# A change to a kernel

A Trainium2 kernel in raw Bass. Each change is traced through the code before it is run; then its result is given, and at the end why.

## The inputs

From the reference program:

~~~python
kernel_name = 'mk_vit_tower_d2_tok_img768_r4_2e4bf3'
~~~

The reference program's inputs, by name, type and shape:

~~~text
x: float32 [16, 3, 96, 96]
L0_tok_ln1_g: float32 [768]
L0_tok_ln1_b: float32 [768]
L0_tok_W_lin: float32 [768, 192]
L0_tok_b_lin: float32 [192]
L0_tok_ln2_g: float32 [192]
L0_tok_ln2_b: float32 [192]
L0_tok_pos_embedding: float32 [1, 37, 192]
L0_tok_cls_token: float32 [1, 1, 192]
L0_attn_W_in: float32 [192, 768]
L0_attn_W_x: float32 [384, 128]
L0_attn_W_dt: float32 [384, 384]
L0_attn_b_dt: float32 [384]
L0_attn_A_log: float32 [64]
L0_attn_D: float32 [384]
L0_attn_W_out: float32 [384, 192]
L0_ffn_gate_weight: float32 [8, 192]
L0_ffn_w1: float32 [8, 192, 768]
L0_ffn_b1: float32 [8, 768]
L0_ffn_w2: float32 [8, 768, 192]
L0_ffn_b2: float32 [8, 192]
L1_attn_w_qkv: float32 [192, 576]
L1_attn_w_out: float32 [192, 192]
L1_attn_b_out: float32 [192]
L1_attn_ln_g: float32 [192]
L1_attn_ln_b: float32 [192]
L1_ffn_Wg: float32 [192, 8]
L1_ffn_W1: float32 [8, 192, 384]
L1_ffn_b1: float32 [8, 384]
L1_ffn_W2: float32 [8, 384, 192]
L1_ffn_b2: float32 [8, 192]
~~~

## The kernel

This version passes the check below. Parts that the changes do not touch are left out, as marked.

~~~python
from contextlib import ExitStack
import concourse.bass as bass
from concourse import mybir
ALU = mybir.AluOpType
ACT = mybir.ActivationFunctionType
F32 = mybir.dt.float32
FR = mybir.dt.float32r
BF16 = mybir.dt.bfloat16
I32 = mybir.dt.int32
AX_X = mybir.AxisListType.X
B, CH, IMG, PATCH = 16, 3, 96, 16
G = IMG // PATCH
N = G * G
T = N + 1
TOK = B * T
# ... lines 16 to 22 left out
E = 8
# ... lines 24 to 73 left out
def build_tower(nc, A, out):
    with ExitStack() as whole:
# ... lines 76 to 99 left out
        build_moe(nc, A, sem, sb_in, bank, locals(), layer=0)
        build_attention(nc, A, sem, sb_in, bank, locals())
        build_moe(nc, A, sem, sb_in, bank, locals(), layer=1, out=out)
# ... lines 103 to 918 left out
def build_moe(nc, A, sem, sb_in, bank, g, layer, out=None):
# ... lines 920 to 922 left out
    tag = f"moe{layer}"
    H = (H0, H1)[layer]
    MC = H // 128
    row_b1 = (ROW_B0, ROW_B1)[layer]
    gelu = (ACT.Gelu_apprx_tanh, ACT.Gelu)[layer]
    W1, W2, b2_d = ((A["L0_ffn_w1"], A["L0_ffn_w2"], A["L0_ffn_b2"]),
                    (A["L1_ffn_W1"], A["L1_ffn_W2"], A["L1_ffn_b2"]))[layer]
# ... lines 930 to 932 left out
    with ExitStack() as ctx:
# ... lines 934 to 941 left out
        x_lo = sb("x_lo", [128, 2, TOK], FR)
# ... lines 943 to 958 left out
        s_pad = sem(f"{tag}_padded")
# ... lines 960 to 972 left out
        s_acc = sem(f"{tag}_accumulated")
        s_fin = sem(f"{tag}_sum_transposed")
        s_lg = sem(f"{tag}_logits")
        s_ch = sem(f"{tag}_chain")
        s_ei = sem(f"{tag}_exp_in")
        s_ex = sem(f"{tag}_exp")
        s_g = sem(f"{tag}_gates")
        s_gp = sem(f"{tag}_gates_transposed")
        s_o = sem(f"{tag}_stored")
        L = dict(g["norm"], base=(LN_MOE0, LN_MOE1)[layer])
        WAYS, ROUNDS = 8, 10
        if layer == 0:
            s_ct = sem(f"{tag}_counted")
            s_tt = sem(f"{tag}_total")
            s_sT = sem(f"{tag}_scores_ready")
            s_sTp = sem(f"{tag}_scores_transposed")
            s_oi = sem(f"{tag}_offset_in")
            s_of = sem(f"{tag}_offset")
            tri = sb("tri", [E, E])
            scT = sb("scT", [E, TPAD])
            eq = sb("eq", [E, TOK])
            pre = sb("pre", [E, TOK])
            ones_r = sb("ones_r", [E, TOK])
            cnt = sb("cnt", [128, WAYS], BF16)
            ones_b = sb("ones_b", [128, 128], BF16)
            thr = sb("thr", [128, 1])
            cand = sb("cand", [128, WAYS], I32)
            sel = sb("sel", [128, WAYS])
            digit = sb("digit", [128, WAYS])
            digits = sb("digits", [128, ROUNDS, WAYS], I32)
            above = sb("above", [128, WAYS, TT5 * E])
            need = sb("need", [128, 1])
            lim = sb("lim", [E, 1])
        else:
            w_g = sb("w_g", [P, K, E])
            s_wg = sem("w_g_loaded")
            s_gd = sem(f"{tag}_gates_copied")
            em = sb("em", [128, TT5, E])
            key = sb("key", [128, TT5, E])
            oh = [sb(f"oh_{n}", [128, TT5, E]) for n in range(2)]
            top = [sb(f"top_{n}", [128, TT5]) for n in range(2)]
            pr = [sb(f"pr_{n}", [128, TT5]) for n in range(2)]
            fin = sb("fin", [128, TT5, D])
        with nc.Block() as block:
            @block.sync
            def _(sp):
                def load1(e, s):
                    sp.dma_start(w1[s][:, 0, :], W1[bass.ds(e, 1), 0:128, :].rearrange("a p d -> p (a d)")).then_inc(s_w1[s], 16)
                    for at in (0, 64):
                        sp.dma_start(w1[s][at:at + 64, 1, :],
                                     W1[bass.ds(e, 1), 128:D, :].rearrange("a p d -> p (a d)")).then_inc(s_w1[s], 16)
                def load2(e, s):
                    sp.dma_start(w2[s][:, :, :], W2[bass.ds(e, 1)].rearrange("a (m p) d -> p (a m) d", p=128)).then_inc(s_w2[s], 16)
                if layer == 1:
                    sp.dma_start(w_g[:, :, :], A["L1_ffn_Wg"].rearrange("(k p) e -> p k e", p=P)).then_inc(s_wg, 16)
                sp.dma_start(b2[:, :], b2_d).then_inc(s_b2, 16)
                for s in range(2):
                    load1(s, s)
                    load2(s, s)
                for s in range(2):
                    sp.wait_ge(s_sp1, s + 1)
                    load1(s + 2, s)
                with sp.Fori(1, E // 2 - 1) as i:
                    for s in range(2):
                        sp.wait_ge(s_sp2, 2 * i + s - 1)
                        load2(2 * i + s, s)
                        sp.wait_ge(s_sp1, 2 * i + s + 1)
                        load1(2 * i + s + 2, s)
                for e in range(E - 2, E):
                    sp.wait_ge(s_sp2, e - 1)
                    load2(e, e % 2)
                if layer == 1:
                    ov = out.rearrange("b t d -> (b t) d")
                    sp.wait_ge(s_fin, TT5 + TT5)
                    sp.dma_start(ov[0:512].rearrange("(i p) d -> p i d", p=128), fin[:, 0:4, :]).then_inc(s_o, 16)
                    sp.dma_start(ov[512:TOK], fin[0:LAST, 4, :]).then_inc(s_o, 16)
                    sp.wait_ge(s_o, 32)
            @block.gpsimd
            def _(pool):
                pool.memset(xn[:, :, TOK:TPAD], 0.0).then_inc(s_pad, 1)
                pool.memset(valid[:, 0:1], 1.0).then_inc(s_pad, 1)
# ... lines 1054 to 1059 stand in the diff
                if layer == 0:
                    for j in range(WAYS):
                        pool.memset(digit[:, j:j + 1], float(j)).then_inc(s_pad, 1)
                    pool.memset(scT[:, :], 0.0).then_inc(s_pad, 1)
                    pool.memset(ones_r[:, :], 1.0).then_inc(s_pad, 1)
                    pool.memset(ones_b[:, :], 1.0).then_inc(s_pad, 1)
                    pool.memset(cnt[:, :], 0.0).then_inc(s_pad, 1)
                    pool.memset(gT[:, :], 0.0).then_inc(s_pad, 1)
                    pool.affine_select(out=tri[:, :], in_=ones[0:E, 0:E], compare_op=ALU.is_ge, fill=0.0,
                                       base=-1, pattern=[[1, E]], channel_multiplier=-1).then_inc(s_pad, 1)
                else:
                    for e in range(E):
                        pool.memset(em[:, :, e:e + 1], float(e - E)).then_inc(s_pad, 1)
                for s in range(2):
                    pool.wait_ge(s_w1[s], 48)
                    pool.wait_ge(s_whi, s + 1)
                    pool.tensor_tensor(w1_p[s][1][:, :], w1[s][:, 0, :], w1_p[s][0][:, 0, :].bitcast(F32),
                                       ALU.subtract).then_inc(s_spa, 1)
                    pool.wait_ge(s_spa, s + 1)
                    up = w1_p[s][0][64:128, 1, :]
                    pool.tensor_tensor(up, w1[s][64:128, 1, :], up.bitcast(F32), ALU.subtract).then_inc(s_sp1, 1)
                    pool.wait_ge(s_sp1, s + 1)
                for s in range(2):
                    pool.wait_ge(s_w2[s], 16)
                    pool.wait_ge(s_whi, 2 + s + 1)
                    pool.tensor_tensor(w2_p[s][1][:, :, :], w2[s][:, :, :], w2_p[s][0][:, :, :].bitcast(F32),
                                       ALU.subtract).then_inc(s_sp2, 1)
                def expert(e, s, opening=False):
                    for m in range(MC):
                        if m == 0 and not opening:
                            pool.wait_ge(s_m2, NB2 * (e - 1))
                        pool.wait_ge(s_hhi, MC * e + m + 1)
                        pool.tensor_tensor(hid_p[s][1][:, m, :], hid[(s * MC + m) % 3][:, :],
                                           hid_p[s][0][:, m, :].bitcast(F32), ALU.subtract).then_inc(s_hlo, 1)
                expert(0, 0, opening=True)
                expert(1, 1, opening=True)
# ... lines 1096 to 1102 stand in the diff
                pe.wait_ge(L["out"], L["base"] + 2)
                pe.wait_ge(s_pad, n_pad)
                wg = w_g if layer == 1 else V[:, ROW_GW:ROW_GW + K * E].rearrange("p (e k) -> p k e", k=K)
                def logits():
                    if layer == 1:
                        pe.wait_ge(s_wg, 16)
                    for i in range(TT5):
                        for k in range(K):
                            mm = pe.matmul(bank(7)[:, i * E:(i + 1) * E], xn[:, k, i * 128:(i + 1) * 128], wg[:, k, :],
                                           start=(k == 0), stop=(k == K - 1))
                    mm.then_inc(s_lg, 1)
                logits()
                def total(n):
                    pe.wait_ge(s_ct, n + 1)
                    pe.matmul(bank(7)[:, 64:64 + WAYS], ones_b[:, :], cnt[:, :], start=True, stop=True).then_inc(s_tt, 1)
                def product1(e, s, turn, opening=False, between=None):
                    pe.wait_ge(s_sp1, e + 1)
                    for m in range(MC):
                        if not (opening and e == 0 and m < 2):
                            pe.wait_ge(s_hid, MC * e + m - 1)
                        for p, (a, b) in enumerate(HALVES):
                            c = slice(m * 128, (m + 1) * 128)
# ... lines 1125 to 1131 stand in the diff
                        if between:
                            between()
                def product2(e, s, turn, opening=False, between=None):
                    pe.wait_ge(s_sp2, e + 1)
                    pe.wait_ge(s_hlo, MC * (e + 1))
                    for j in range(NB2):
                        if not opening:
                            pe.wait_ge(s_acc, NB2 * e - NB2 + j + 1)
                        for i in range(2 * j, min(2 * j + 2, TT5)):
                            c = min(128, TOK - i * 128)
                            n = 0
                            for m in range(MC):
                                for hi, wi in PASSES:
                                    mm = pe.matmul(bank(4 + j)[0:c, (i % 2) * D:(i % 2 + 1) * D],
                                                   hid_p[s][hi][:, m, i * 128:i * 128 + c], w2_p[s][wi][:, m, :],
                                                   start=(n == 0), stop=(n == 3 * MC - 1))
                                    n += 1
                            if i == min(2 * j + 1, TT5 - 1):
                                mm.then_inc(s_m2, 1)
                            if between:
                                between()
                def turn_scores():
                    pe.wait_ge(s_sT, 1)
                    for i in range(TT5):
                        t = pe.transpose(bank(5, 2)[0:E, i * 128:(i + 1) * 128], sc[:, i, :], ident[:, :])
                    t.then_inc(s_sTp, 1)
                def offset():
                    pe.wait_ge(s_oi, 1)
                    pe.matmul(bank(7)[0:E, 80:81], tri[:, :], pre[:, TOK - 1:TOK], start=True, stop=True).then_inc(s_of, 1)
                def turn_gates():
                    pe.wait_ge(s_g, 1)
                    for i in range(TT5):
                        t = pe.transpose(bank(7)[:, 128 + i * E:128 + (i + 1) * E], gT[:, i * 128:(i + 1) * 128], ident[0:E, 0:E])
                    t.then_inc(s_gp, 1)
                pe.wait_ge(s_xhi, 2 + len(SHIFTS))
                pe.wait_ge(s_xlo, 2 + len(SHIFTS) + len(TWICE))
                if layer == 0:
                    steps = [None, None, turn_scores] + [lambda n=n: total(n) for n in range(ROUNDS + 1)] + [offset, turn_gates]
                    def one_step():
                        step = steps.pop(0) if steps else None
                        if step:
                            step()
                    product1(0, 0, 0, opening=True, between=one_step)
                    product1(1, 1, 0, between=one_step)
                    product2(0, 0, 0, opening=True, between=one_step)
                    assert not steps
                else:
                    product1(0, 0, 0, opening=True)
                    product1(1, 1, 0)
                    pe.wait_ge(s_gd, 1)
                    for i in range(TT5):
                        t = pe.transpose(bank(5, 2)[0:E, i * 128:(i + 1) * 128], gate[:, i, :], ident[:, :])
                    t.then_inc(s_gp, 1)
                    pe.wait_ge(s_g, 1)
                    product2(0, 0, 0, opening=True)
                product1(2, 0, 1)
                product2(1, 1, 0)
                product1(3, 1, 1)
                with pe.Fori(1, E // 2 - 1) as i:
                    for s in range(2):
                        product2(2 * i + s, s, i)
                        product1(2 * i + s + 2, s, i + 1)
                product2(E - 2, 0, E // 2 - 1)
                product2(E - 1, 1, E // 2 - 1)
                pe.wait_ge(s_acc, NB2 * E)
                pe.wait_ge(s_b2, 16)
                if layer == 0:
                    for m in range(K):
                        for i in range(TT5):
                            n = 128 if i < TT5 - 1 else LAST
                            o = bank(2 * m, 2)[0:P, i * 128:i * 128 + n]
                            pe.matmul(o, b2[:, m * P:(m + 1) * P], gT[:, i * 128:i * 128 + n], start=True, stop=False)
                            mm = pe.matmul(o, acc[:, i, m * P:(m + 1) * P], ident[:, 0:n], start=False, stop=True)
                        mm.then_inc(s_fin, 1)
                else:
                    for i in range(TT5):
                        n = 128 if i < TT5 - 1 else LAST
                        pe.matmul(bank(i)[0:n, 0:D], gT[:, i * 128:i * 128 + n], b2[:, :], start=True, stop=False,
                                  skip_group_check=True)
                        for k in range(K):
# ... lines 1212 to 1215 left out
            def _(act):
# ... lines 1217 to 1228 left out
                if layer == 0:
# ... lines 1230 to 1232 left out
                act.wait_ge(s_pad, n_pad)
# ... lines 1234 to 1255 left out
            def _(dve):
# ... lines 1257 to 1269 left out
                dve.tensor_tensor(x_lo[0:P, 0, :], xn[:, 0, 0:TOK], x_hi[0:P, 0, :].bitcast(F32), ALU.subtract).then_inc(s_xlo, 1)
                dve.wait_ge(s_xlo, 1)
                for row, at, blk in SHIFTS:
                    dve.tensor_copy(x_lo[at:at + 32, blk, :], x_k1[1][row:row + 32, :]).then_inc(s_xlo, 1)
                dve.wait_ge(s_pad, n_pad)
                if layer == 0:
# ... lines 1276 to 1279 left out
                if layer == 0:
# ... lines 1281 to 1290 left out
                    for n in range(ROUNDS):
                        c_f = cand[:, :].bitcast(F32)
                        link(dve.tensor_tensor(above[:, :, :],
                                               sc[:, :, :].rearrange("p i e -> p (i e)").unsqueeze(1).to_broadcast([128, WAYS, TT5 * E]),
                                               c_f.unsqueeze(2).to_broadcast([128, WAYS, TT5 * E]), ALU.is_ge))
# ... lines 1296 to 1301 left out
                        link(dve.scalar_tensor_tensor(sel[:, :], bank(7)[:, 64:64 + WAYS], float(CAP), c_f, ALU.is_ge, ALU.mult))
                        link(dve.tensor_reduce(thr[:, :], sel[:, :], AX_X, ALU.max))
                        if n + 1 < ROUNDS:
                            link(dve.tensor_tensor(cand[:, :], digits[:, n + 1, :],
                                                   thr[:, :].bitcast(I32).to_broadcast([128, WAYS]), ALU.bitwise_or))
# ... lines 1307 to 1380 left out
                if layer == 0:
# ... lines 1382 to 1410 left out
~~~

## The check

Each version is built for the chip and then run in the instruction-level simulator with its race detector on. The run must end, and the outputs must be finite and agree with the reference within bounds. A version can fail by a data race, a semaphore race, a deadlock, NaN or inf, wrong values, a read of memory that it has not written, or a refusal by the build. The simulator fills memory that was never written with NaN and refuses most reads of bytes that still belong to an earlier tile.

## Change 1, to the kernel above

~~~diff
--- before.py
+++ after.py
@@ -1054,6 +1054,8 @@
                 pool.memset(valid[:, 1:2], 0.0).then_inc(s_pad, 1)
                 pool.memset(acc[:, TT5 - 1, :], 0.0).then_inc(s_pad, 1)
                 pool.wait_ge(s_pad, 4)
+                pool.memset(x_lo[64:128, 1, :].bitcast(F32), 0.0).then_inc(s_pad, 1)
+                pool.wait_ge(s_pad, 5)
                 for c, fill in ((0, 0.0), (1, -1.0)):
                     pool.affine_select(out=valid[:, c:c + 1], in_=valid[:, c:c + 1], compare_op=ALU.is_ge, fill=fill,
                                        base=LAST - 1, pattern=[[0, 1]], channel_multiplier=-1).then_inc(s_pad, 1)
@@ -1096,7 +1098,7 @@
                 with pool.Fori(1, E // 2) as i:
                     for s in range(2):
                         expert(2 * i + s, s)
-            n_pad = 12 + WAYS if layer == 0 else 6 + E
+            n_pad = 13 + WAYS if layer == 0 else 7 + E
             @block.tensor
             def _(pe):
                 layer_norm_pe(pe, L, h, sq, over[:, :], [bank(0), bank(1)], [bank(2), bank(3)], HALVES)
@@ -1125,7 +1127,7 @@
                             w_hi, w_lo = w1_p[s]
                             for n, (w, x) in enumerate(((w_hi[:, 0, c], x_hi[:, 0, a:b]), (w_lo[:, c], x_hi[:, 0, a:b]),
                                                         (w_hi[:, 0, c], x_lo[:, 0, a:b]), (w_hi[:, 1, c], x_hi[:, 1, a:b]),
-                                                        (w_hi[0:64, 1, c], x_lo[0:64, 1, a:b]))):
+                                                        (w_hi[:, 1, c], x_lo[:, 1, a:b]))):
                                 mm = pe.matmul(bank(2 * ((s * MC + m) % 2) + p)[:, 0:b - a], w, x,
                                                start=(n == 0), stop=(n == 4))
                         mm.then_inc(s_m1, 1)
~~~

### Trace

1. Hunks in order.
   - Hunk 1 (Pool): after `pool.wait_ge(s_pad, 4)` it adds a memset of `x_lo[64:128, 1, :].bitcast(F32)` with an `s_pad` increment, then `pool.wait_ge(s_pad, 5)`.
   - Hunk 2: `n_pad` rises by one in both layers.
   - Hunk 3 (PE): the fifth pass of `product1` goes from `w_hi[0:64, 1, c]`, `x_lo[0:64, 1, a:b]` to all 128 partitions of both. PSUM banks, `start`, `stop` and `s_m1` stay.

2. Count of `s_pad`. Pool increments for the `xn` pad, two `valid` columns and `acc` give 4. The new memset gives 5, and two `affine_select` give 7. Layer 0 adds 8 `digit` memsets (15), then `scT`, `ones_r`, `ones_b`, `cnt`, `gT` and `tri`: 21. `13 + WAYS` is 21. Layer 1 adds 8 `em` memsets: 15, and `7 + E` is 15. Both totals are reached exactly, so no wait starves and none can pass with one increment missing.

3. Can different increments satisfy the new waits? Before `wait_ge(s_pad, 4)` exactly four increments exist. The fifth is issued only after that wait, and the selects only after `wait_ge(s_pad, 5)`. Each threshold has one meaning. The printed PE and DVE waits, and the ACT wait on line 1233, use `n_pad`, which is bound before those functions run. Any other `s_pad` wait in the left-out DVE or ACT lines cannot be seen.

4. Is the memset legal? The Trainium skill's GPSIMD page lists memset among Pool operations, and `x_lo` is an SBUF tile `[128, 2, TOK]`. Start partition 64, 64 partitions, TOK = 16 * 37 = 592 elements of 4 bytes: inside the tile and aligned, byte offset 2368 within each row. float32r has the width of F32, so the bitcast keeps the shape.

5. Could the builder object that bytes written as F32 are read as FR by a matmul? Zero has the same bits in either format, so the value is exact. The Trainium skill does not say whether such a producer is checked, and no printed line settles it. This stays a risk without evidence of a fault.

6. What does the fifth pass now compute? `load1` puts rows 128:D on partitions 0..63 and again on 64..127 of `w1[s][:, 1, :]`, so D is 192. Pool rewrites `w1_p[s][0][64:128, 1, :]` with `w1` minus its rounded value, so `w_hi[:, 1]` holds the high part below and the residual above. Pass four uses it against `x_hi[:, 1]`. Pass five now gives high * `x_lo` from the lower 64 rows plus residual * 0 from the upper ones. The residual is finite, so the added term is exactly 0 and the sum is the old one.

7. Are the upper weight rows written before the read? For experts 0 and 1, `s_sp1` is incremented by the instruction that writes `up`, and PE does `pe.wait_ge(s_sp1, e + 1)` first: 1, then 2. In the middle, `product1(4, 0, 2)` waits for 5, and the last, `product1(7, 1, 3)`, for 8. Pass four already reads the same bytes under that wait. Overwriting them for expert e + 2 must already be held off until pass four of the same group is done. Pass five carries the `s_m1` increment of the group, and PE matmuls complete in program order, so the wider read adds no later reader.

8. Are the upper `x_lo` rows zero and ordered? PE waits `pe.wait_ge(s_pad, n_pad)` before `logits()` and every `product1`. The full count includes the memset's completion, which closes the NaN question. Tiles are per call, and the memset runs in both layers.

9. Does another engine write those bytes? DVE writes `x_lo[0:P, 0, :]`, which is block 0, then `x_lo[at:at + 32, blk, :]` from `x_k1[1]` over SHIFTS. `SHIFTS` is left out. With P = D/K, taken as 96, its rows 0, 32, 64 are x rows 96, 128, 160, which belong at (96, block 0), (0, block 1), (32, block 1). Block 0 on partitions 96..127 is a different byte range from block 1. The old `[0:64]` slice agrees with nothing being kept in the upper rows.

10. Matmul shape: both operands now start at partition 0 with 128 rows, like pass four; the moving width is `b - a` and the output is one bank. The operands stay FR on both sides. The accumulation group is still n = 0..4 with one `start` and one `stop`. Neither SBUF space nor PSUM use changes.

11. Pool neighbours: the next instructions touch `valid` only, and the extra wait depends only on Pool's own memset, so no cycle forms.

12. Weighing: no certain fault appears. The riskiest access is PE's read of `x_lo[64:128, 1, a:b]`, closed by `pe.wait_ge(s_pad, n_pad)` with the raised count. What remains is a possible builder objection to the F32-typed producer and the unseen `SHIFTS`. The forecast is a pass.

Verdict before the run: it passes the check (chance of passing: 76 in 100).

### Result

The version passed the check. It also gave the right result on a Trainium2 chip.

## Why change 1 passed

A near version failed with a data race:

~~~text
RaceCondition: Serialization hazard (Pool instruction with Q7 core 4 writing SBUF partitions 64-79 then Pool instruction with Q7 core 0 writing SBUF partitions 64-79): the earlier instruction is Pool instruction #147 and engine Pool is only synchronized with Pool instructions through #143 when the current instruction issues; two Q7 cores both reading, or both writing, the same 16 SBUF partitions at the same time can corrupt data and hang the Pool engine (seen on trn2 hardware). Make the Pool engine wait for the earlier instruction's completion before it issues the current one.
Earlier instruction:
[cut]
~~~

From that version to this one:

~~~diff
--- before.py
+++ after.py
@@ -1054,4 +1054,5 @@
                 pool.memset(valid[:, 1:2], 0.0).then_inc(s_pad, 1)
                 pool.memset(acc[:, TT5 - 1, :], 0.0).then_inc(s_pad, 1)
+                pool.wait_ge(s_pad, 4)
                 pool.memset(x_lo[64:128, 1, :].bitcast(F32), 0.0).then_inc(s_pad, 1)
                 pool.wait_ge(s_pad, 5)
~~~

The riskiest place is the start partition of the added memset. Pool cores are counted from an operand's start partition. `acc[:, TT5 - 1, :]` starts at 0, so core 4 writes partitions 64-79. `x_lo[64:128, 1, :]` starts at 64, so core 0 writes those same partitions. The tiles differ, but the partitions do not. The GPSIMD page states that consecutive Pool instructions are no barrier between cores. The message adds that two cores writing the same 16 partitions at once can corrupt data and hang Pool.

`pool.wait_ge(s_pad, 4)` closes this: exactly four increments precede it, so all four earlier memsets have completed. The near version lacks only that line, and its message names core 4, then core 0, on partitions 64-79. Instruction #147 is likely the `acc` memset, the last of the four; synchronization reached only #143.

`pool.wait_ge(s_pad, 5)` gives the same protection on the other side, before `affine_select` on `valid`, whose cores count from 0 again. A version without that wait was not run.

The arithmetic holds too. The zeroed upper rows of `x_lo` multiply finite residuals and add zero, and `n_pad` matches 21 and 15 increments, so PE reads after the memset.

The trace in hindsight. The forecast was right, but the trace never met the risk that the near version exposes. Step 11 looked at Pool's neighbours only forward and only for a cycle ("the next instructions touch `valid` only"); it did not compare start partitions 0 and 64. Step 3 counted the four increments before `wait_ge(s_pad, 4)` correctly, yet used them only for threshold meaning. Steps 2, 6 and 8 soundly close the count, the value and the PE order. Recounted: 4 + 1 + 2 + 8 + 6 = 21 and 4 + 1 + 2 + 8 = 15. Step 9 rested on the left-out `SHIFTS` and an assumed P of 96; step 5 left the builder's view of an F32 write open, and the passed build settles it for this memset.

To carry over. When a Pool instruction starting at a nonzero partition is added among Pool instructions starting at 0, map cores to partitions from each start, and check for a completion wait on both sides, even where the tiles differ.
